# A change to a kernel

A Trainium2 kernel in raw Bass. Each change is traced through the code before it is run; then its result is given, and at the end why.

## The inputs

From the reference program:

~~~python
kernel_name = 'mk_gnn_ffn_d2_gnn_r8_4e0767'
~~~

The reference program's inputs, by name, type and shape:

~~~text
x: float32 [1250, 512]
src: int32 [20000]
dst: int32 [20000]
edge_attr_4: float32 [20000, 4]
edge_attr_8: float32 [20000, 8]
edge_weight: float32 [20000]
L0_gnn_weight: float32 [512, 512]
L0_gnn_bias: float32 [512]
L0_ffn_ln1_g: float32 [512]
L0_ffn_ln1_b: float32 [512]
L0_ffn_wq: float32 [512, 512]
L0_ffn_wk: float32 [512, 512]
L0_ffn_wv: float32 [512, 512]
L0_ffn_wo: float32 [512, 512]
L0_ffn_ln2_g: float32 [512]
L0_ffn_ln2_b: float32 [512]
L0_ffn_wr: float32 [512, 64]
L0_ffn_w1: float32 [64, 512, 256]
L0_ffn_b1: float32 [64, 256]
L0_ffn_w2: float32 [64, 256, 512]
L0_ffn_b2: float32 [64, 512]
L1_gnn_W_up0: float32 [128, 128]
L1_gnn_W_up1: float32 [128, 128]
L1_gnn_W_mlp1: float32 [8, 64]
L1_gnn_W_mlp2: float32 [64, 64]
L1_gnn_W_mlp3: float32 [64, 64]
L1_gnn_W_mlp4: float32 [64, 512]
L1_gnn_W_out0: float32 [256, 128]
L1_gnn_W_out1: float32 [256, 128]
L1_ffn_router_w1: float32 [128, 512]
L1_ffn_router_b1: float32 [128]
L1_ffn_router_w2: float32 [8, 128]
L1_ffn_router_b2: float32 [8]
L1_ffn_norm_s_w: float32 [512]
L1_ffn_norm_s_b: float32 [512]
L1_ffn_norm_t_w: float32 [512]
L1_ffn_norm_t_b: float32 [512]
L1_ffn_sp_in_w: float32 [4, 1536, 512]
L1_ffn_sp_in_b: float32 [4, 1536]
L1_ffn_sp_out_w: float32 [4, 512, 512]
L1_ffn_sp_out_b: float32 [4, 512]
L1_ffn_tq_w: float32 [4, 512, 512]
L1_ffn_tq_b: float32 [4, 512]
L1_ffn_tk_w: float32 [4, 512, 512]
L1_ffn_tk_b: float32 [4, 512]
L1_ffn_tv_w: float32 [4, 512, 512]
L1_ffn_tv_b: float32 [4, 512]
L1_ffn_tp_w: float32 [4, 512, 512]
L1_ffn_tp_b: float32 [4, 512]
L1_ffn_cross_in_w: float32 [1536, 512]
L1_ffn_cross_in_b: float32 [1536]
L1_ffn_cross_out_w: float32 [512, 512]
L1_ffn_cross_out_b: float32 [512]
L1_ffn_norm_mlp_w: float32 [512]
L1_ffn_norm_mlp_b: float32 [512]
L1_ffn_mlp_w1: float32 [2048, 512]
L1_ffn_mlp_b1: float32 [2048]
L1_ffn_mlp_w2: float32 [512, 2048]
L1_ffn_mlp_b2: float32 [512]
~~~

## The kernel

This version passes the check below. Parts that the changes do not touch are left out, as marked.

~~~python
from contextlib import ExitStack, contextmanager
import numpy as np
import concourse.bass as bass
from concourse import mybir
F32 = mybir.dt.float32
BF16 = mybir.dt.bfloat16
I32 = mybir.dt.int32
U32 = mybir.dt.uint32
ALU = mybir.AluOpType
ACT = mybir.ActivationFunctionType
AX = mybir.AxisListType.X
N = 1250
D = 512
TN = 125
NT = N // TN
# ... lines 16 to 36 left out
COLS = [slice(0, 512), slice(512, 1024), slice(1024, N)]
# ... lines 38 to 94 left out
def normalize(nc, c, src, first_out=None, last_out=None, double=False, targets=(), column=None,
              send=None, columns=()):
    column = column or (lambda k: slice(128 * k, 128 * k + 128))
    with ExitStack() as ctx:
# ... lines 99 to 107 left out
        with stage(nc, "loaded", "loaded2", "own", "var", "rooted", "normed", "turned", "copied", "stored", "copied2",
# ... lines 109 to 131 left out
            def _(dve):
                own = Chain(dve, own_s)
                for k, (a, b) in enumerate(passes):
# ... lines 135 to 188 left out
def project_tokens(nc, c, src_t, nk, w_d, out_d, bias_d=None, residuals=(), width=D, send=None, columns=()):
    with ExitStack() as ctx:
# ... lines 191 to 196 left out
        with stage(nc, "weights", "res0", "res1", "summed", "added", "st0", "st1", "own", "sent") as (
# ... lines 198 to 233 left out
            def _(dve):
                own = Chain(dve, own_s)
                dve.wait_ge(weights, 16 * (nk // 4 + (bias is not None)))
                for i in range(NT):
# ... lines 238 to 247 left out
                    for n, t in enumerate(terms):
# ... lines 249 to 253 left out
def project_features(nc, c, src_t, w_d, bias_d, nout, dst_t, residual_t=None, func=None, pick=None):
    with ExitStack() as ctx:
# ... lines 256 to 259 left out
        units = [(o, s) for o in range(nout) for s in COLS]
        with stage(nc, "weights", "summed", "done") as (block, weights, summed, done):
# ... lines 262 to 268 left out
            def _(pe):
                pe.wait_ge(weights, 32)
                for u, (o, s) in enumerate(units):
# ... lines 272 to 277 left out
            if func is None:
                @block.vector
                def _(dve):
                    dve.wait_ge(weights, 32)
                    for u, (o, s) in enumerate(units):
# ... lines 283 to 290 left out
            else:
                @block.scalar
                def _(act):
                    act.wait_ge(weights, 32)
                    for u, (o, s) in enumerate(units):
# ... lines 296 to 298 left out
def mlp(nc, c, src_t, w1_d, w2_d, b1, b2_d, parts, out_d):
# ... lines 300 to 306 left out
    with ExitStack() as ctx:
# ... lines 308 to 319 left out
        py = ctx.enter_context(nc.psum_tensor(f"ml_py_{nc.next_id()}", [128, 6, 512], F32))
        with stage(nc, "w_in0", "w_in1", "parts_in", "with_part", "with_bias", "s_high", "s_low", "w_high", "w_low",
# ... lines 322 to 357 left out
            def _(pe):
                pe.wait_ge(s_high, DC)
                pe.wait_ge(s_low, DC)
                for n in range(len(CH) + 1):
                    if n < len(CH):
# ... lines 363 to 367 left out
                        for m, (a, b) in enumerate(pieces[g]):
                            terms = [(w, x, k) for w, x in ((w1_hi, s_hi), (w1_hi, s_lo), (w1_lo, s_hi)) for k in range(DC)]
                            for t, (w, x, k) in enumerate(terms):
# ... lines 371 to 373 left out
                    if n >= 1:
# ... lines 375 to 380 left out
                        for i in range(len(groups[g])):
                            terms = ((h_hi, w2_hi), (h_hi, w2_lo), (h_lo, w2_hi))
                            for t, (x, w) in enumerate(terms):
# ... lines 384 to 387 left out
            def _(act):
# ... lines 389 to 397 left out
                for n, (g, o) in enumerate(CH):
# ... lines 399 to 403 left out
                    for m, (a, b) in enumerate(pieces[g]):
# ... lines 405 to 407 left out
            def _(dve):
                def split(n):
                    dve.wait_ge(w_high, 2 * n + 2)
                    if n >= 3:
                        dve.wait_ge(y_sum, n - 2)
                    dve.tensor_tensor(w1_lo[:, n % 3, :, :], w1[:, n % 2, :, :], w1_hi[:, n % 3, :, :].bitcast(F32),
                                      ALU.subtract).then_inc(w_low, 1)
                    dve.tensor_tensor(w2_lo[:, n % 3, :], w2[:, n % 2, :], w2_hi[:, n % 3, :].bitcast(F32),
                                      ALU.subtract).then_inc(w_low, 1)
                def finish(g):
                    dve.wait_ge(y_sum, OC * (g + 1))
                    for i, t in enumerate(groups[g]):
                        dve.wait_ge(with_bias, t + 1)
                        dve.tensor_tensor(res[:, t, :], res[:, t, :], py[0:TN, i, :], ALU.add).then_inc(finished, 1)
                for k in range(DC):
                    dve.wait_ge(s_high, k + 1)
                    dve.tensor_tensor(s_lo[:, k, :], src_t[:, k, :], s_hi[:, k, :].bitcast(F32), ALU.subtract)\
                        .then_inc(s_low, 1)
                split(0)
                for n, (g, o) in enumerate(CH):
                    if n + 1 < len(CH):
                        split(n + 1)
                    w = pieces[g][-1][1]
                    dve.wait_ge(h_made, n + 1)
                    if n >= 2:
                        dve.wait_ge(y_sum, n - 1)
                    dve.tensor_copy(h_hi[:, n % 2, 0:w], h[:, n % 2, 0:w]).then_inc(h_high, 1)
                    dve.wait_ge(h_high, n + 1)
                    dve.tensor_tensor(h_lo[:, n % 2, 0:w], h[:, n % 2, 0:w], h_hi[:, n % 2, 0:w].bitcast(F32),
                                      ALU.subtract).then_inc(h_low, 1)
                    if n == OC:
                        finish(0)
                finish(1)
def attention(nc, c, q_src, kv_src, out_t, wq_d, wk_d, wv_d, bq_d, bk_d, bv_d, causal=False, pick=None, send=None):
    biased = bq_d is not None
    F32R = mybir.dt.float32r
    with ExitStack() as ctx:
        sb = lambda name, shape, dt=F32: ctx.enter_context(nc.sbuf_tensor(f"{name}_{nc.next_id()}", shape, dt))
        wq, wk, wv = (sb(f"at_w{n}", [128, DC, 128]) for n in "qkv")
        bias_all = sb("at_ball", [128, 3, HEADS // 2])
        bias = sb("at_bias", [128, 3])
        bq, bk, bv = (bias[:, n:n + 1] for n in range(3))
        q_two = [sb(f"at_q{h}", [128, N], F32R) for h in range(2)]
        k_hi = [sb(f"at_kh{h}", [128, N], F32R) for h in range(2)]
        k_lo = [sb(f"at_kl{h}", [128, N], F32R) for h in range(2)]
        v_two = sb("at_v", [TN, NT, 2, 2, HD], F32R)
        p = sb("at_p", [TN, 2, N])
        p_hi = sb("at_phi", [TN, 2, NT, 2 * TN], F32R)
        p_lo = sb("at_plo", [TN, 2, NT, 2 * TN], F32R)
        sums = sb("at_sums", [128, 2, 3, 2 * TN])
        whole = sb("at_whole", [128, 2 * TN])
        diag = sb("at_diag", [TN, 4, TN])
        ones = sb("at_ones", [TN, 128])
        neg_max = sb("at_max", [TN, 2 * NT])
        total = sb("at_sum", [TN, 2 * NT])
        inverse = sb("at_inv", [TN, 2 * NT])
        if send is not None:
            table_d, rows, slots = send
            SEND = EC // (HEADS // 2)
            rows_now = sb("at_rows", [TN, SEND, ROW])
            slots_now = sb("at_slots", [TN, SEND], I32)
        pscore = ctx.enter_context(nc.psum_tensor(f"at_ps_{nc.next_id()}", [128, 5, 512], F32))
        pturn = ctx.enter_context(nc.psum_tensor(f"at_pt_{nc.next_id()}", [128, 2, 512], F32))
        pout = ctx.enter_context(nc.psum_tensor(f"at_po_{nc.next_id()}", [128, 512], F32))
        TAIL = N - 1024
        flat = pscore[:, :, :].rearrange("p a b -> p (a b)")
        score = [flat[:, 0:N], flat[:, 5 * 512 - N:5 * 512]]
        pieces = [[(0, 512), (512, 1024), (1024, N)], [(TAIL, TAIL + 512), (TAIL + 512, N), (0, TAIL)]]
        units = [(h, i) for m in range(0, NT, 2) for h in range(2) for i in (m, m + 1)]
        NU = len(units)
        keys = [(i // 2 * 2 + 2 if causal else NT) for _, i in units]
        parts = [-(-n // 4) for n in keys]
        upto = lambda u: sum(parts[:u])
        q_bank = [pscore[:, n, :] for n in range(3)]
        k_bank = [pscore[:, 3, :], pscore[:, 4, :], pscore[:, 0, :]]
        v_bank = [pturn[:, 0, :], pturn[:, 1, :], pout]
        def load(sp, e, pair, which, sem):
            for dst, src in which:
                sp.dma_start(dst[:, :, :], src(e, pair)).then_inc(sem, 16)
        def project(pe, w, src, dst, s, ready):
# ... lines 488 to 500 stand in the diff
                    r = slice(64 * h, 64 * h + 64)
# ... lines 502 to 514 stand in the diff
                    dve.wait_ge(k_high, 4 * n + 4)
                    for to in (r, other):
                        dve.scalar_tensor_tensor(k_lo[h][to, s], k_bank[n][r, 0:s.stop - s.start],
                                                 bk[r, 0:1], k_hi[h][r, s].bitcast(F32), ALU.add, ALU.subtract)\
                            .then_inc(k_low, 1)
            dve.wait_ge(q_lo, 6)
            dve.wait_ge(k_low, 12)
        def scale_q(pool, loaded, scaled):
            pool.wait_ge(loaded, 32)
            pool.tensor_scalar(wq[:, :, :], wq[:, :, :], HD ** -0.5, None, ALU.mult).then_inc(scaled, 1)
            pool.wait_ge(scaled, 1)
        with stage(nc, "filled", "loaded", "v_loaded", "bias_in", "scaled", "bias_set", "q_sum", "k_sum", "q_hi", "q_lo",
                   "k_high", "k_low") as (
                block, filled, loaded, v_loaded, bias_in, scaled, bias_set, q_sum, k_sum, q_hi, q_lo, k_high, k_low):
            @block.vector
            def _(dve):
                dve.memset(ones[:, :], 1.0).then_inc(filled, 1)
                if not biased:
# ... lines 533 to 543 stand in the diff
                for n, s in enumerate(COLS):
                    project(pe, wq, q_src, q_bank[n], s, q_sum)
                for n in range(2):
                    project(pe, wk, kv_src, k_bank[n], COLS[n], k_sum)
                pe.wait_ge(q_lo, 2)
                project(pe, wk, kv_src, k_bank[2], COLS[2], k_sum)
            @block.sync
            def _(sp):
                e = sp.value_load(pick, min_val=0, max_val=3) if pick is not None else None
                load(sp, e, 0, ((wq, wq_d), (wk, wk_d)), loaded)
                load(sp, e, 0, ((wv, wv_d),), v_loaded)
                sp.wait_ge(v_loaded, 16)
                if biased:
                    for n, b in enumerate((bq_d, bk_d, bv_d)):
                        sp.dma_start(bias_all[:, n, :], b(e)).then_inc(bias_in, 16)
            @block.gpsimd
            def _(pool):
                scale_q(pool, loaded, scaled)
                if biased:
                    pool.wait_ge(bias_in, 48)
                    pool.tensor_scalar(bias_all[:, 0, :], bias_all[:, 0, :], HD ** -0.5, None, ALU.mult).then_inc(scaled, 1)
                    pool.wait_ge(scaled, 2)
                else:
                    pool.wait_ge(filled, 2)
                pool.tensor_copy(bias[:, :], bias_all[:, :, 0]).then_inc(bias_set, 1)
                pool.wait_ge(bias_set, 1)
        def turn(pair, last):
            with stage(nc, "loaded", "v_loaded", "scaled", "q_sum", "k_sum", "v_sum", "q_hi", "q_lo", "k_high", "k_low", "v_high",
                       "v_low", "scored", "masked", "max_ready", "exp_done", "inv_done", "diag_made", "turned", "hi_done", "lo_done",
                       "pv_done", "out_read", "whole_made", "o_done", "last_made", "bias_set", "staged", "sent") as (
                    block, loaded, v_loaded, scaled, q_sum, k_sum, v_sum, q_hi, q_lo, k_high, k_low, v_high, v_low, scored,
                    masked, max_ready, exp_done, inv_done, diag_made, turned, hi_done, lo_done, pv_done, out_read, whole_made,
                    o_done, last_made, bias_set, staged, sent):
                @block.sync
                def _(sp):
                    if last:
                        return
                    e = sp.value_load(pick, min_val=0, max_val=3) if pick is not None else None
                    load(sp, e, pair + 1, ((wq, wq_d), (wk, wk_d)), loaded)
                    sp.wait_ge(v_sum, NT)
                    load(sp, e, pair + 1, ((wv, wv_d),), v_loaded)
                    sp.wait_ge(loaded, 32)
                    sp.wait_ge(v_loaded, 16)
                @block.gpsimd
                def _(pool):
                    pool.tensor_copy(bv, bias_all[:, 2, bass.ds(pair, 1)]).then_inc(bias_set, 1)
                    if not last:
                        pool.tensor_copy(bias[:, 0:2], bias_all[:, 0:2, bass.ds(pair + 1, 1)].rearrange("p n a -> p (n a)"))\
                            .then_inc(bias_set, 1)
                    pool.wait_ge(bias_set, 1 + (not last))
                    if send is not None:
                        pool.tensor_copy(rows_now[:, :, :], rows[:, bass.ds(pair * SEND, SEND), :]).then_inc(staged, 1)
                        pool.tensor_copy(slots_now[:, :], slots[:, bass.ds(pair * SEND, SEND)]).then_inc(staged, 1)
                        pool.wait_ge(staged, 2)
                    def finish(m):
                        pool.wait_ge(out_read, 6 * m + 6)
                        pool.tensor_tensor(whole[:, :], sums[:, m % 2, 0, :], sums[:, m % 2, 1, :], ALU.add)\
                            .then_inc(whole_made, 1)
                        pool.wait_ge(whole_made, (1 + biased) * m + 1)
                        dst = out_t[:, bass.ds(pair, 1), 2 * TN * m:2 * TN * m + 2 * TN].rearrange("p a n -> p (a n)")
                        if biased:
                            pool.tensor_tensor(whole[:, :], whole[:, :], sums[:, m % 2, 2, :], ALU.mult).then_inc(whole_made, 1)
                            pool.wait_ge(whole_made, 2 * m + 2)
                            pool.tensor_tensor(dst, whole[:, :], bv.to_broadcast((128, 2 * TN)), ALU.add).then_inc(o_done, 1)
                        else:
                            pool.tensor_tensor(dst, whole[:, :], sums[:, m % 2, 2, :], ALU.mult).then_inc(o_done, 1)
                        pool.wait_ge(o_done, m + 1)
                    for u in range(NU):
                        if u >= 8 and u % 4 == 0:
                            finish(u // 4 - 2)
                        pool.wait_ge(inv_done, u + 1)
                        if u >= 4:
                            pool.wait_ge(pv_done, (u - 4) // 2 + 1)
                        pool.tensor_scalar(diag[:, u % 4, :], c.ident[0:TN, 0:TN], inverse[:, u:u + 1], None, ALU.mult)\
                            .then_inc(diag_made, 1)
                        pool.wait_ge(diag_made, u + 1)
                        if u == NU // 2 and not last:
                            scale_q(pool, loaded, scaled)
                        if send is not None:
                            for t in range(SEND * u // NU, SEND * (u + 1) // NU):
                                pool.indirect_dma_start(
                                    table_d, bass.IndirectOffsetOnAxis(ap=slots_now[:, t:t + 1], axis=0),
                                    rows_now[:, t, :], None).then_inc(sent, 16)
                    finish(NU // 4 - 2)
                    if send is not None:
                        pool.wait_ge(sent, 16 * SEND)
                @block.tensor
                def _(pe):
                    def project_v(tiles):
                        for i in tiles:
                            for k in range(DC):
                                ins = pe.matmul(v_bank[i // 4][0:TN, 128 * (i % 4):128 * (i % 4) + 128],
                                                kv_src[:, k, TN * i:TN * i + TN], wv[:, k, :],
                                                start=(k == 0), stop=(k == DC - 1))
                            ins.then_inc(v_sum, 1)
                    def score_part(u, n):
                        if not u < NU:
                            return
                        h, i = units[u]
                        w = TN * keys[u]
                        there = [(a, min(b, w)) for a, b in pieces[u % 2] if a < w]
                        if n >= len(there):
                            return
                        a, b = there[n]
                        if u >= 2 and n == 0:
                            pe.wait_ge(exp_done, u - 1)
                        if u >= 1 and a == (0 if u % 2 else 1024):
                            pe.wait_ge(exp_done, u)
                        for m, k in enumerate((k_hi[h], k_lo[h])):
                            ins = pe.matmul(score[u % 2][0:TN, a:b], q_two[h][:, TN * i:TN * i + TN], k[:, a:b],
                                            start=(m == 0), stop=(m == 1))
                        if n == len(there) - 1:
                            ins.then_inc(scored, 1)
# ... lines 657 to 665 stand in the diff
                        if g >= 2:
                            pe.wait_ge(lo_done, g - 1)
                        for j in range(4 * n, min(4 * n + 4, keys[u])):
                            ins = pe.transpose(pturn[0:TN, g % 2, TN * (j % 4):TN * (j % 4) + TN],
                                               p[:, u % 2, TN * j:TN * j + TN], c.ident[0:TN, 0:TN])
                        ins.then_inc(turned, 1)
                    def duo_sum(q, half):
                        if not 0 <= q < NU // 2:
                            return
# ... lines 675 to 681 stand in the diff
                                pe.matmul(pout[:, TN * (2 + m):TN * (3 + m)], ones[:, :],
                                          diag[:, (2 * q + m) % 4, :], start=True, stop=True)
                        src = (p_hi, p_lo)[half]
                        for j in range(keys[u]):
                            ins = pe.matmul(pout[:, 0:2 * TN], v_two[:, j, h, :, :].rearrange("p a d -> p (a d)"),
                                            src[:, q % 2, j, :], start=(half == 0 and j == 0),
                                            stop=(half == 1 and j == keys[u] - 1))
                        if half == 1:
# ... lines 690 to 702 stand in the diff
                        if s == NU:
                            pe.wait_ge(scaled, 1)
                            pe.wait_ge(exp_done, NU - 1)
                            project(pe, wq, q_src, q_bank[0], COLS[0], q_sum)
                        if s == NU + 1:
                            project(pe, wq, q_src, q_bank[1], COLS[1], q_sum)
                        if s == NU + 2:
                            pe.wait_ge(exp_done, NU)
                            project(pe, wq, q_src, q_bank[2], COLS[2], q_sum)
                    if not last:
                        for n in range(2):
                            project(pe, wk, kv_src, k_bank[n], COLS[n], k_sum)
                        pe.wait_ge(q_lo, 2)
                        project(pe, wk, kv_src, k_bank[2], COLS[2], k_sum)
                @block.scalar
                def _(act):
                    def high_part(u, n):
                        if not 0 <= u < NU or n >= parts[u]:
                            return
                        if u % 2 == 0 and n == 0 and u >= 4:
                            act.wait_ge(pv_done, u // 2 - 1)
                        g = upto(u) + n
                        act.wait_ge(turned, g + 1)
                        m = min(4, keys[u] - 4 * n)
                        act.activation(p_hi[:, u // 2 % 2, 4 * n:4 * n + m, TN * (u % 2):TN * (u % 2) + TN],
                                       pturn[0:TN, g % 2, 0:TN * m].rearrange("p (a b) -> p a b", b=TN),
                                       ACT.Copy).then_inc(hi_done, 1)
                    for s in range(NU + 4):
                        if s > 2:
                            high_part(s - 2, 0)
                            high_part(s - 2, 1)
                        if 1 <= s <= NU:
                            t = s - 1
                            act.wait_ge(max_ready, t + 1)
                            if t >= 2:
                                act.wait_ge(turned, upto(t - 1))
                            w = TN * keys[t]
                            act.activation(p[:, t % 2, 0:w], score[t % 2][0:TN, 0:w], ACT.Exp,
                                           bias=neg_max[:, t:t + 1], accum_out=total[:, t:t + 1]).then_inc(exp_done, 1)
                        if s == 2:
                            for n in range(3):
                                m = min(4, NT - 4 * n)
                                act.wait_ge(v_sum, 4 * n + m)
                                act.activation(v_two[:, 4 * n:4 * n + m, :, 0, :],
                                               v_bank[n][0:TN, 0:128 * m].rearrange("p (a h d) -> p a h d", a=m, h=2),
                                               ACT.Copy).then_inc(v_high, 1)
# ... lines 749 to 754 stand in the diff
                            if q >= 4:
                                act.wait_ge(o_done, q // 2 - 1)
                            r = slice(HD * units[2 * q][0], HD * units[2 * q][0] + HD)
                            act.activation(sums[r, q // 2 % 2, 0, :], pout[0:HD, 0:2 * TN], ACT.Copy).then_inc(out_read, 1)
# ... lines 759 to 766 stand in the diff
                        if 2 <= s <= NU + 1:
                            dve.wait_ge(exp_done, s - 1)
                            dve.reciprocal(inverse[:, s - 2:s - 1], total[:, s - 2:s - 1]).then_inc(inv_done, 1)
                        if 1 <= s <= NU:
                            u = s - 1
                            w = TN * keys[u]
                            dve.wait_ge(scored, u + 1)
                            if causal:
                                m = TN * (2 - u % 2)
                                late = score[u % 2][0:TN, w - m:w]
                                dve.tensor_tensor(late, late, c.causal[:, 0:m], ALU.add).then_inc(masked, 1)
                                dve.wait_ge(masked, u + 1)
                            dve.tensor_reduce(neg_max[:, u:u + 1], score[u % 2][0:TN, 0:w], AX, ALU.max, negate=True)\
                                .then_inc(max_ready, 1)
                        if s == 2:
                            for n in range(3):
                                m = min(4, NT - 4 * n)
                                dve.wait_ge(v_high, n + 1)
                                dve.tensor_tensor(v_two[:, 4 * n:4 * n + m, :, 1, :],
                                                  v_bank[n][0:TN, 0:128 * m].rearrange("p (a h d) -> p a h d", a=m, h=2),
                                                  v_two[:, 4 * n:4 * n + m, :, 0, :].bitcast(F32), ALU.subtract).then_inc(v_low, 1)
                        u = s - 2
                        for n in range(parts[u] if 0 <= u < NU else 0):
                            g = upto(u) + n
                            dve.wait_ge(hi_done, g + 1)
                            if u % 2 == 0 and n == 0 and u >= 4:
                                dve.wait_ge(pv_done, u // 2 - 1)
                            m = min(4, keys[u] - 4 * n)
# ... lines 795 to 800 stand in the diff
                    dve.tensor_tensor(whole[:, :], sums[:, m % 2, 0, :], sums[:, m % 2, 1, :], ALU.add).then_inc(last_made, 1)
                    dve.wait_ge(last_made, 1)
                    dve.tensor_tensor(whole[:, :], whole[:, :], sums[:, m % 2, 2, :], ALU.mult).then_inc(last_made, 1)
                    dve.wait_ge(last_made, 2)
                    dst = out_t[:, bass.ds(pair, 1), 2 * TN * m:2 * TN * m + 2 * TN].rearrange("p a n -> p (a n)")
# ... lines 806 to 812 stand in the diff
def send_edges(pool, send, columns, sent):
    table_d, rows, slots = send
    for t in columns:
        pool.indirect_dma_start(table_d, bass.IndirectOffsetOnAxis(ap=slots[:, t:t + 1], axis=0),
                                rows[:, t, :], None).then_inc(sent, 16)
    pool.wait_ge(sent, 16 * len(columns))
def place_edges(nc, c, key_d, other_d, w_d, a4_d, a8_d, table_d, tile_base, rows, slot_i, send=None, columns=()):
    with ExitStack() as ctx:
        sb = lambda name, shape, dt=F32: ctx.enter_context(nc.sbuf_tensor(f"{name}_{nc.next_id()}", shape, dt))
        key = sb("so_key", [TN, EC], I32)
        rows_i = rows[:, :, :].bitcast(I32)
        other = sb("so_other", [TN, EC], I32)
        w = sb("so_w", [TN, EC])
        a4 = sb("so_a4", [TN, EC * 4])
        a8 = sb("so_a8", [TN, EC * 8])
        zero = sb("so_zero", [128, NS * ROW])
        keyf = sb("so_keyf", [TN, EC])
        bucket = sb("so_bucket", [TN, EC])
        oh = sb("so_oh", [TN, NT, EC], BF16)
        flat = sb("so_flat", [128, NT * EC])
        run = sb("so_run", [128, NT * EC])
        start = sb("so_start", [128, NT + 1])
        count = sb("so_count", [128, NT])
        count_i = sb("so_counti", [128, NT], I32)
        ntile = sb("so_ntile", [128, NT])
        off = sb("so_off", [128, NT])
        delta = sb("so_delta", [128, NT])
        val = sb("so_val", [TN, NT, EC])
        slot = sb("so_slot", [TN, EC])
        part_i = sb("so_parti", [TN, EC], I32)
        tile_i = sb("so_tilei", [TN, EC], I32)
        base = sb("so_base", [128, NS])
        ps = ctx.enter_context(nc.psum_tensor(f"so_ps_{nc.next_id()}", [128, 8, 512], F32))
        B = 3 * EC
        banks = [(n, 3 * n, min(3, NT - 3 * n)) for n in range(-(-NT // 3))]
        row3 = lambda d: d.rearrange("(p t) c -> p (t c)", p=TN)
        with stage(nc, "loaded", "own", "zeroed", "hot", "counted", "placed", "filled", "sent") as (
                block, loaded, own_s, zeroed, hot, counted, placed, filled, sent):
            @block.sync
            def _(sp):
                sp.dma_start(key[:, :], key_d.rearrange("(p t) -> p t", p=TN)).then_inc(loaded, 16)
                sp.dma_start(other[:, :], other_d.rearrange("(p t) -> p t", p=TN)).then_inc(loaded, 16)
                sp.dma_start(w[:, :], w_d.rearrange("(p t) -> p t", p=TN)).then_inc(loaded, 16)
                sp.dma_start(a4[:, :], row3(a4_d)).then_inc(loaded, 16)
                sp.dma_start(a8[:, :], row3(a8_d)).then_inc(loaded, 16)
                sp.wait_ge(zeroed, 1)
                sp.dma_start(table_d.rearrange("(p t) c -> p (t c)", p=128), zero[:, :]).then_inc(filled, 16)
                sp.wait_ge(filled, 16)
            @block.tensor
            def _(pe):
                pe.wait_ge(hot, NT)
                for n, j, m in banks:
                    pe.matmul(ps[:, n, 0:m * EC], c.ones[0:TN, :], oh[:, j:j + m, :].rearrange("p a b -> p (a b)"),
                              start=True, stop=True).then_inc(counted, 1)
                for n, j, m in banks:
                    pe.matmul(ps[0:TN, 4 + n, 0:m * EC], c.lower[0:TN, 0:TN],
                              oh[:, j:j + m, :].rearrange("p a b -> p (a b)"), start=True, stop=True).then_inc(counted, 1)
            @block.vector
            def _(dve):
                dve.memset(zero[:, :], 0.0).then_inc(zeroed, 1)
                own = Chain(dve, own_s)
                dve.wait_ge(loaded, 80)
                own.mark(dve.tensor_copy(rows_i[:, :, 0], other[:, :]))
                own.mark(dve.tensor_copy(rows[:, :, 2], w[:, :]))
                own.mark(dve.memset(rows[:, :, 3], 0.0))
                own.mark(dve.tensor_copy(rows[:, :, 4:8], a4[:, :].rearrange("p (t c) -> p t c", c=4)))
                own.mark(dve.tensor_copy(rows[:, :, 8:16], a8[:, :].rearrange("p (t c) -> p t c", c=8)))
                own.step(dve.tensor_copy(keyf[:, :], key[:, :]))
                own.step(dve.tensor_scalar(bucket[:, :], keyf[:, :], float(TN), None, ALU.is_ge))
                for j in range(2, NT):
                    own.step(dve.scalar_tensor_tensor(bucket[:, :], keyf[:, :], float(TN * j), bucket[:, :],
                                                      ALU.is_ge, ALU.add))
                own.mark(dve.scalar_tensor_tensor(rows[:, :, 1], bucket[:, :], -float(TN), keyf[:, :],
                                                  ALU.mult, ALU.add))
                for j in range(NT):
                    dve.tensor_scalar(oh[:, j, :], bucket[:, :], float(j), None, ALU.is_equal).then_inc(hot, 1)
                for n, j, m in banks:
                    dve.wait_ge(counted, n + 1)
                    own.mark(dve.tensor_copy(flat[:, j * EC:(j + m) * EC], ps[:, n, 0:m * EC]))
                own.join()
# ... lines 893 to 913 left out
                for n, j, m in banks:
# ... lines 915 to 1013 left out
        both = sb("rt_both", [TN, NT, EXPERTS], BF16)
        before = sb("rt_before", [TN, NT, EXPERTS])
# ... lines 1016 to 1146 left out
def run_experts(nc, c, z_d, slot_tok, w1_d, w2_d, y_d):
    TURN, SLOTS, XS = 16, 8, 4
    MC = FF // 128
    with ExitStack() as ctx:
# ... lines 1151 to 1162 left out
        py = ctx.enter_context(nc.psum_tensor(f"mo_py_{nc.next_id()}", [128, 2, 512], F32))
# ... lines 1164 to 1179 left out
        def turn(g, last):
            with stage(nc, "now_ready", "turned", "xt_ready", "h_sum", "h_ready", "y_sum", "y_ready", "y0", "y1",
# ... lines 1182 to 1184 left out
                loads = TURN - SLOTS if last else TURN
# ... lines 1186 to 1277 left out
def combine_experts(nc, c, y_d, y_row, gate, acc, out_d):
    with ExitStack() as ctx:
# ... lines 1280 to 1283 left out
        with stage(nc, "ready", "added", "stored", *(f"got{i}" for i in range(NT))) as (
# ... lines 1285 to 1300 left out
            def _(dve):
# ... lines 1302 to 1306 left out
                for n, (i, k) in enumerate(steps):
# ... lines 1308 to 1439 left out
def graph_sum1(nc, c, table_d, tile_base, nodes_d, h_d, w4_d, out0_d, out1_d, x_d, out_d):
    HG = GE // 2
    with ExitStack() as ctx:
# ... lines 1443 to 1610 left out
        with stage(nc, "loaded", "turned", "copied", "summed", "added", "stored") as (
# ... lines 1612 to 1620 left out
            def _(pe):
                for i in range(NT):
# ... lines 1623 to 1631 left out
                    for o, (a, b) in enumerate(((0, 4), (5, 1), (6, 2), (7, 3))):
                        for n, k in enumerate((a, b)):
# ... lines 1634 to 1850 left out
~~~

## The check

Each version is built for the chip and then run in the instruction-level simulator with its race detector on. The run must end, and the outputs must be finite and agree with the reference within bounds. A version can fail by a data race, a semaphore race, a deadlock, NaN or inf, wrong values, a read of memory that it has not written, or a refusal by the build. The simulator fills memory that was never written with NaN and refuses most reads of bytes that still belong to an earlier tile.

## Change 1, to the kernel above

~~~diff
--- before.py
+++ after.py
@@ -488,13 +488,15 @@
             for k in range(DC):
                 ins = pe.matmul(dst[:, 0:s.stop - s.start], w[:, k, :], src[:, k, s], start=(k == 0), stop=(k == DC - 1))
             ins.then_inc(ready, 1)
-        def high_halves(act, q_sum, k_sum, q_hi, k_high):
-            for n, s in enumerate(COLS):
+        def q_high(act, banks, q_sum, q_hi):
+            for n in banks:
+                s = COLS[n]
                 act.wait_ge(q_sum, n + 1)
                 for h in range(2):
                     r = slice(64 * h, 64 * h + 64)
                     act.activation(q_two[h][r, s], q_bank[n][r, 0:s.stop - s.start], ACT.Identity,
                                    bias=bq[r, 0:1]).then_inc(q_hi, 1)
+        def k_highs(act, k_sum, k_high):
             for n, s in enumerate(COLS):
                 act.wait_ge(k_sum, n + 1)
                 for h in range(2):
@@ -502,13 +504,15 @@
                     for to in (r, slice(64 - 64 * h, 128 - 64 * h)):
                         act.activation(k_hi[h][to, s], k_bank[n][r, 0:s.stop - s.start], ACT.Identity,
                                        bias=bk[r, 0:1]).then_inc(k_high, 1)
-        def low_halves(dve, q_hi, k_high, q_lo, k_low):
-            for n, s in enumerate(COLS):
+        def q_low(dve, banks, q_hi, q_lo):
+            for n in banks:
+                s = COLS[n]
                 for h in range(2):
                     r, other = slice(64 * h, 64 * h + 64), slice(64 - 64 * h, 128 - 64 * h)
                     dve.wait_ge(q_hi, 2 * n + 2)
                     dve.scalar_tensor_tensor(q_two[h][other, s], q_bank[n][r, 0:s.stop - s.start], bq[r, 0:1],
                                              q_two[h][r, s].bitcast(F32), ALU.add, ALU.subtract).then_inc(q_lo, 1)
+        def k_lows(dve, q_lo, k_high, k_low):
             for n, s in enumerate(COLS):
                 for h in range(2):
                     r, other = slice(64 * h, 64 * h + 64), slice(64 - 64 * h, 128 - 64 * h)
@@ -533,11 +537,13 @@
                     dve.memset(bias_all[:, :, :], 0.0).then_inc(filled, 1)
                 dve.wait_ge(filled, 1 + (not biased))
                 dve.wait_ge(bias_set, 1)
-                low_halves(dve, q_hi, k_high, q_lo, k_low)
+                q_low(dve, range(3), q_hi, q_lo)
+                k_lows(dve, q_lo, k_high, k_low)
             @block.scalar
             def _(act):
                 act.wait_ge(bias_set, 1)
-                high_halves(act, q_sum, k_sum, q_hi, k_high)
+                q_high(act, range(3), q_sum, q_hi)
+                k_highs(act, k_sum, k_high)
             @block.tensor
             def _(pe):
                 pe.wait_ge(scaled, 1)
@@ -657,9 +663,9 @@
                     def turn_part(u, n):
                         if not 0 <= u < NU or n >= parts[u]:
                             return
-                        if u == 0 and n == 0:
-                            pe.wait_ge(v_high, 3)
-                            pe.wait_ge(v_low, 3)
+                        if upto(u) + n < 2:
+                            pe.wait_ge(v_high, upto(u) + n + 1)
+                            pe.wait_ge(v_low, upto(u) + n + 1)
                         if n == 0:
                             pe.wait_ge(exp_done, u + 1)
                         g = upto(u) + n
@@ -675,7 +681,10 @@
                         h, u = units[2 * q][0], 2 * q + 1
                         if half == 0:
                             pe.wait_ge(lo_done, upto(u + 1))
-                            if q >= 1:
+                            if q == 0:
+                                pe.wait_ge(v_high, 3)
+                                pe.wait_ge(v_low, 3)
+                            else:
                                 pe.wait_ge(out_read, 3 * q)
                             pe.wait_ge(diag_made, 2 * q + 2)
                             for m in range(2):
@@ -690,13 +699,15 @@
                             ins.then_inc(pv_done, 1)
                     for s in range(NU + 4):
                         if s == 2:
-                            project_v(range(NT))
+                            project_v(range(2, NT))
                         turn_part(s - 2, 0)
                         turn_part(s - 2, 1)
                         score_part(s, 0)
                         score_part(s, 1)
                         duo_sum((s - 4) // 2, s % 2)
                         turn_part(s - 2, 2)
+                        if s == 1:
+                            project_v(range(2))
                         score_part(s, 2)
                         if last:
                             continue
@@ -749,6 +760,9 @@
                             high_part(0, 0)
                             high_part(0, 1)
                         high_part(s - 2, 2)
+                        if s == NU + 3 and not last:
+                            act.wait_ge(bias_set, 2)
+                            q_high(act, (0, 1), q_sum, q_hi)
                         if s >= 5 and s % 2 == 1:
                             q = (s - 5) // 2
                             act.wait_ge(pv_done, q + 1)
@@ -759,8 +773,8 @@
                             act.activation(sums[r, q // 2 % 2, 1, :], pout[HD:2 * HD, 0:2 * TN], ACT.Copy).then_inc(out_read, 1)
                             act.activation(sums[r, q // 2 % 2, 2, :], pout[r, 2 * TN:4 * TN], ACT.Copy).then_inc(out_read, 1)
                     if not last:
-                        act.wait_ge(bias_set, 2)
-                        high_halves(act, q_sum, k_sum, q_hi, k_high)
+                        q_high(act, (2,), q_sum, q_hi)
+                        k_highs(act, k_sum, k_high)
                 @block.vector
                 def _(dve):
                     for s in range(NU + 4):
@@ -795,6 +809,8 @@
                             at = (slice(None), u // 2 % 2, slice(4 * n, 4 * n + m), slice(TN * (u % 2), TN * (u % 2) + TN))
                             dve.tensor_tensor(p_lo[at], pturn[0:TN, g % 2, 0:TN * m].rearrange("p (a b) -> p a b", b=TN),
                                               p_hi[at].bitcast(F32), ALU.subtract).then_inc(lo_done, 1)
+                    if not last:
+                        q_low(dve, (0, 1), q_hi, q_lo)
                     m = NU // 4 - 1
                     dve.wait_ge(out_read, 6 * m + 6)
                     dve.wait_ge(o_done, m)
@@ -806,7 +822,8 @@
                     dve.tensor_tensor(dst, whole[:, :], bv.to_broadcast((128, 2 * TN)), ALU.add).then_inc(last_made, 1)
                     dve.wait_ge(last_made, 3)
                     if not last:
-                        low_halves(dve, q_hi, k_high, q_lo, k_low)
+                        q_low(dve, (2,), q_hi, q_lo)
+                        k_lows(dve, q_lo, k_high, k_low)
         with nc.Fori(0, HEADS // 2 - 1) as pair:
             turn(pair, False)
         turn(HEADS // 2 - 1, True)
~~~

### Trace

**Step 1. Hunks in order.**
- `high_halves` splits into `q_high(act, banks, q_sum, q_hi)` and `k_highs(act, k_sum, k_high)`. They touch `q_bank` and `k_bank` (pscore), `q_two`, `k_hi`, `bq` and `bk`.
- `low_halves` splits into `q_low(dve, banks, q_hi, q_lo)` and `k_lows(dve, q_lo, k_high, k_low)`.
- The first stage calls the halves with `range(3)`.
- `turn_part`: the waits on `v_high` and `v_low` become 1 for g=0 and 2 for g=1. They guard pturn banks 0 and 1.
- `duo_sum`: q=0 takes over the wait for 3 on both. It guards pout and `v_two`.
- PE loop: V tiles 0 and 1 move to s=1, and tiles 2..9 stay at s=2.
- ACT loop: at s=NU+3 it waits `bias_set` 2 and runs `q_high` for banks 0 and 1. After the loop come bank 2 and `k_highs`.
- DVE: `q_low` for (0, 1) runs before the last output sum, and bank 2 plus `k_lows` after it.

**Step 2. Do the split helpers keep their arguments and counts?**
`q_high` uses `s = COLS[n]`, waits `q_sum >= n+1`, and increments `q_hi` twice per bank. `q_low` waits `q_hi >= 2n+2`, that is 2, 4 and 6. Calling with (0, 1) and then (2,) gives the same sequence as `range(3)`.
`k_lows` ends with `dve.wait_ge(q_lo, 6)` and `dve.wait_ge(k_low, 12)`, and `q_lo` is passed in. `k_highs` gives 4 increments per piece against the wait `4 * n + 4`. In the first stage the calls join into the old order. The counts are consistent.

**Step 3. V tiles 0 and 1 at s=1: are the operand and the bank free?**
`project_v` reads `wv`. The previous trip's sync engine, or the first stage's, waits `v_loaded` 16 before its stage ends, so the weights are present. The stage helper itself is left out, but the old s=0 score matmuls rest on the same boundary for `q_two`.
The tiles go to `v_bank[0]`, which is pturn bank 0, columns 0..255. At s=0 and s=1 no `turn_part` passes `0 <= u` (u is -2 or -1), and ACT and DVE read only `score`, which is pscore. Nobody else is in bank 0.
The next overwrite of `wv` waits `v_sum` NT. TensorE matmuls complete in program order, as the Trainium skill states in "TensorE: Matmul & The Clock Gate", so `v_sum` 10 still means all ten tiles.

**Step 4. Do the split groups damage the accumulation bits?**
Each tile is a closed run of DC matmuls with `start=(k == 0)`. Between tile 1 and tile 2 come `score_part(1, 2)` and the rest of s=1, all in pscore. A new `start` in bank 0 clears bits of finished tiles but keeps their data, and nothing adds to them later. The values of tiles 0 and 1 survive.

**Step 5. Bank reuse by the transposes, first trips, non-causal.**
keys=10, so parts=3 and u=0 has g=0, 1, 2.
- g=0 writes pturn bank 0. It waits `v_high` 1 and `v_low` 1, the ACT and DVE reads of tiles 0..3 (n=0).
- g=1 writes bank 1 and waits 2 and 2, the reads of tiles 4..7.
- g=2 writes bank 0 and waits `lo_done` 1. DVE's g=0 read follows `hi_done` 1, so both readers are done.

Could g=0's transpose meet an ACT read in bank 0? ACT's n=1 and n=2 copies read bank 1 and pout, while `high_part(0, 0)` waits `turned` 1. The banks stay apart.

**Step 6. The same in the causal case.**
u=0 and u=1 have keys 2 and one part each, so g=0 belongs to u=0 and g=1 to u=1 at s=3. The condition is `upto(u) + n < 2`, so u=1 waits 2 and 2, as bank 1 needs. A test on u alone would have missed it; this one goes by g. g=2 is u=2 and waits `lo_done` 1.

**Step 7. pout and `v_two`.**
`v_bank[2]` is pout (tiles 8 and 9). The first other writer of pout is `duo_sum(0, 0)` at s=4. At s=2 and 3, q is -1 and it returns. There `v_high` 3 and `v_low` 3 come before the `ones`/`diag` matmuls and before any read of `v_two`. q=0 half 1 follows on the same queue. Later q keeps `out_read 3 * q`.

**Step 8. Deadlock around s=1 and s=2.**
`project_v(range(2))` waits for nothing. `score_part(1, 2)` then waits `exp_done` 1, which needs `max_ready` 1 and `scored` 1, all issued at s=0. PE at s=2 issues tiles 2..9 with no wait, then waits `v_high` 1. ACT at s=2 runs exp for t=1 (`max_ready` 2 from `scored` 2, already issued), then waits `v_sum` 4, 8, 10. DVE's v loop needs only `v_high`. g=2's `lo_done` 1 needs `hi_done` 1, which ACT gives after its V copies. No cycle forms.

**Step 9. The early Q on ACT: s=23 with NU=20.**
ACT waits `bias_set` 2, which Pool gives at its start, then `q_sum` 1 and 2. PE gives these at s=20 and s=21 after `scaled` 1 and `exp_done` 19. Pool runs `scale_q` at u=10 after `loaded` 32. ACT gave `exp_done` 20 at its own s=20.
Does PE, to reach the end of s=21, need an `out_read` that ACT gives only after s=23? `duo_sum(8, 0)` at s=20 waits `out_read` 24, that is q=0..7, the last at ACT's s=19. `duo_sum(8, 1)` adds none. `turn_part(19, ...)` at s=21 needs `lo_done` from ACT's and DVE's s=20 and 21. So ACT gets through. `duo_sum(9, 0)` waits 27, which ACT gives at s=21.

**Step 10. Are `q_two` and the banks free at that time?**
`q_high` overwrites `q_two` columns 0..1023, which the scores read. ACT has passed exp t=19, which needs `max_ready` 20 and hence `scored` 20: every score matmul is complete. Bank 0 and bank 1 hold only score[0] (flat 0..1249), and PE writes them after `exp_done` 19, the last read of u=18.
While ACT reads bank 0 or 1, PE may write bank 2 (s=22) or banks 3 and 4 (K pieces 0 and 1). Bank 0 is rewritten only after `pe.wait_ge(q_lo, 2)`, which follows ACT's and DVE's reads of it. DVE's bank n read waits `2n+2`, after both ACT reads of that bank.

**Step 11. DVE's early `q_low`.**
It reads `bq`, written by Pool at the trip's start, and is ordered through `bias_set` → ACT → `q_hi`. It writes the other half of `q_two`, again behind `scored` 20. It blocks DVE until ACT's s=23 Q part, and ACT there needs nothing further from DVE, whose s loop is finished. ACT then does q=9: `pv_done` 10 and `o_done` 3 from Pool's finish(2). DVE continues at `out_read` 30 and `o_done` 4. Pool's finish(3) needs `out_read` 24 only. Bank 2 later waits `q_hi` 6, from `q_sum` 3 at PE's s=22. Every wait has a producer ahead of it.

**Step 12. The last turn.**
All Q and K parts stand under `not last`; `project_v(range(2))` precedes `if last: continue`, so V is whole there too.

**Step 13. Weighing.**
No fault was found. The riskiest new access is ACT's early write of `q_two` and read of pscore banks 0 and 1 at s=23. It is closed by `act.wait_ge(max_ready, t + 1)` at t=19 together with `act.wait_ge(q_sum, n + 1)`. The weaker V waits are closed by `pe.wait_ge(v_high, upto(u) + n + 1)`, its `v_low` twin, and the 3s at q=0. The forecast is a pass.

Verdict before the run: it passes the check (chance of passing: 92 in 100).

### Result

The version passed the check.

## Why change 1 passed

A near version failed with a data race:

~~~text
PsumBankConflict: PSUM bank conflict (core 0): PE WRITE(at_pt_14231) and the earlier Activation READ(at_pt_14231) both use PSUM bank 6, partitions 0-31, and nothing orders them: the earlier instruction is Activation instruction #2260 and engine PE is only synchronized with Activation instructions through #2259.
Prior Instruction I-15169 : ACT Activation wait:S[v_sum_14425]>=8 out=[dt.float32r@at_v_14219_set+1024:[[2560, 125], [128, 8], [1, 64]]] in=[dt.float32@at_pt_14231_set+512:[[1024, 125], [1, 512]], 0, 1, 0] func=ActivationFunctionType.Copy  update:S[v_high_14430]++1
[cut]
~~~

From that version to this one:

~~~diff
--- before.py
+++ after.py
@@ -664,7 +664,7 @@
                         if not 0 <= u < NU or n >= parts[u]:
                             return
-                        if u == 0 and n < 2:
-                            pe.wait_ge(v_high, n + 1)
-                            pe.wait_ge(v_low, n + 1)
+                        if upto(u) + n < 2:
+                            pe.wait_ge(v_high, upto(u) + n + 1)
+                            pe.wait_ge(v_low, upto(u) + n + 1)
                         if n == 0:
                             pe.wait_ge(exp_done, u + 1)
~~~

The easiest break is the loosened wait before the first transposes. PE transposes into `pturn[0:TN, g % 2, ...]`, and those two banks also hold V tiles 0..3 and 4..7 until ACT and DVE have copied them.

With `causal`, `keys` gives u=0 and u=1 two tiles each, so `parts` is 1 for both and g=1 belongs to u=1.

The near version's `if u == 0 and n < 2` waits only for g=0 there; g=1 enters bank 1 with no V wait. Its `exp_done` 2 does not help, because ACT issues that exp before the V copies in s=2. The message fits: the ACT read waits `v_sum` >= 8 and starts at `at_pt` + 512, which is the n=1 copy from pturn bank 1. PE is ordered only through #2259, one short of #2260; #2259 is likely the n=0 copy behind `v_high` 1. The part of the message shown names a PE write of `at_pt` without its instruction; in the printed code only u=1's transpose fits, since the next transpose into that bank, g=3, waits `lo_done` 2.

Here `upto(u) + n < 2` counts by g, so g=1 waits `v_high` 2 and `v_low` 2 whichever unit owns it. The check's PSUM bank rule, in the message, decides this; the PSUM page also calls two engines on one bank and quadrant at once an error.

The trace in hindsight. Step 6 decided it: it put g=1 at u=1 under `causal` and said a test on u would miss it, which the near run confirms.

Step 8 is false in "`max_ready` 1 and `scored` 1, all issued at s=0": `scored` 1 is issued at PE's s=0, but DVE gives `max_ready` 1 at its s=1 (`u = s - 1`). Its "`score_part(1, 2)` then waits `exp_done` 1" holds for ten keys only; with two keys that wait falls in `score_part(1, 1)`, before `project_v(range(2))`. Neither makes a cycle.

Step 3 rested on the left-out stage helper. The pass settles, in the simulator, the doubts on the early Q work; the chip is not run.

To carry over. When one wait for all is split into waits per bank, key each wait by the index that picks the bank (here g), and run the case where that index passes to the next unit early, as under `causal`.
